# A change to a kernel

A Trainium2 kernel in Tile for eight cores. Each change is traced through the code before it is run; then its result is given, and at the end why.

## The inputs

From the reference program:

~~~python
kernel_name = 'mk_perceiver_d1_seqx_r4_670a15'
~~~

The reference program's inputs, by name, type and shape, before any split over the cores:

~~~text
x: bfloat16 [4, 256, 256]
ctx_1024: bfloat16 [4, 4096, 256]
L0_xattn_w1_w: bfloat16 [256, 256]
L0_xattn_w1_b: bfloat16 [256]
L0_xattn_w2_w: bfloat16 [256, 512]
L0_xattn_w2_b: bfloat16 [256]
L0_attn_q_w: bfloat16 [256, 256]
L0_attn_q_b: bfloat16 [256]
L0_attn_k_w: bfloat16 [256, 256]
L0_attn_k_b: bfloat16 [256]
L0_attn_v_w: bfloat16 [256, 256]
L0_attn_v_b: bfloat16 [256]
L0_attn_o_w: bfloat16 [256, 256]
L0_attn_o_b: bfloat16 [256]
L0_ffn_gate_w: bfloat16 [8, 256]
L0_ffn_wg: bfloat16 [8, 1024, 256]
L0_ffn_wu: bfloat16 [8, 1024, 256]
L0_ffn_wd: bfloat16 [8, 256, 1024]
~~~

## The kernel

This version passes the check below.

~~~python
import ml_dtypes
import numpy as np
from concourse import bass, mybir
from concourse.replica_groups import get_hbm_peer
BF = mybir.dt.bfloat16
F32 = mybir.dt.float32
I32 = mybir.dt.int32
ACTF = mybir.ActivationFunctionType
OP = mybir.AluOpType
AX = mybir.AxisListType
GROUPS = [list(range(8))]
NEG = -1.0e30
CAP = 64
def input_shard_spec():
    pair = ("core_a", "core_b")
    return {
        "x": (pair, None, None),
        "ctx_1024": (pair, "hbm", None),
    }
def kernel(tc, ins, outs):
    nc = tc.nc
    PE = nc.tensor
    V = nc.vector
    A = nc.scalar
    G = nc.gpsimd
    ident_np = np.eye(128, dtype=np.float32)
    tri_np = np.triu(np.ones((128, 128), np.float32), 1)
    iota_np = np.tile(np.arange(1, 129, dtype=np.float32)[None, :], (128, 1))
    parity = (np.arange(128) // 16) % 2
    par_np = np.stack([1 - parity, parity], axis=1).astype(np.float32)
    const_np = np.concatenate([ident_np, tri_np, iota_np, par_np], axis=1).astype(ml_dtypes.bfloat16)
    q = np.arange(128) % 64
    blk = np.arange(128) // 64
    k = np.arange(128)
    ok = (k[None, :] >= q[:, None]) & (k[None, :] <= q[:, None] + 64)
    first = ok & ((blk[:, None] == 1) | (k[None, :] >= 64))
    mask_np = np.where(np.stack([first, ok]), 0.0, NEG).astype(ml_dtypes.bfloat16)
    const_d = nc.inline_tensor(const_np, name="const_tab")
    mask_d = nc.inline_tensor(mask_np, name="mask_tab")
    with (
        tc.tile_pool(name="sb", bufs=1) as sb,
        tc.tile_pool(name="wk", bufs=2) as wk,
        tc.tile_pool(name="pT", bufs=1, space=bass.MemoryType.PSUM) as pT,
    ):
        def T(shape, dt, name):
            return sb.tile(shape, dt, name=name)
        ring = {"lo": 0, "hi": 2}
        def bank(i, name):
            return pT.tile([128, 512], F32, name=name, tag=f"b{i}")
        def ps2(name="s"):
            ring["lo"] = (ring["lo"] + 1) % 4
            return bank((ring["lo"] + 3) % 4, name)
        def ps(name="m"):
            ring["hi"] = (ring["hi"] + 1) % 4
            return bank(4 + (ring["hi"] + 3) % 4, name)
        def pt(name="t"):
            return ps(name)[:].bitcast(BF)
        wgT = T([128, 2, 1024], BF, "wgT")
        wuT = T([128, 2, 1024], BF, "wuT")
        wdT = T([128, 8, 256], BF, "wdT")
        cst = T([128, 386], BF, "cst")
        x_bf = T([128, 2, 256], BF, "x_bf")
        x_all = T([128, 2, 256], BF, "x_all")
        ctx = T([128, 16, 256], BF, "ctx")
        w1n = T([128, 2, 256], BF, "w1n")
        w1T = T([128, 2, 256], BF, "w1T")
        ctxT = T([128, 2, 2048], BF, "ctxT")
        w2T = T([128, 4, 256], BF, "w2T")
        wT = {nm: T([128, 2, 256], BF, "wT_" + nm) for nm in ("q", "k", "v", "o")}
        mask = T([128, 128], BF, "mask")
        wgn = T([128, 8, 256], BF, "wgn")
        wun = T([128, 8, 256], BF, "wun")
        wdn = T([128, 2, 1024], BF, "wdn")
        wsrc = {nm: ins[f"L0_ffn_{nm}"] for nm in ("wg", "wu", "wd")}
        xin = ins["x"][0]
        csrc = ins["ctx_1024"][0]
        cnat = csrc.rearrange("(n p) d -> p n d", p=128)
        def expert_view(nm, e):
            return wsrc[nm][bass.ds(e, 1), :, :].rearrange("a (n p) d -> p (a n) d", p=128)
        with tc.manual_schedule(engines={mybir.EngineType.SP, mybir.EngineType.Activation}):
            nc.sync.dma_start(out=x_all[:], in_=xin.rearrange("(n p) d -> p n d", p=128))
            A.dma_start(out=cst[:], in_=const_d[:, :])
            nc.sync.dma_start(out=w1n[:], in_=ins["L0_xattn_w1_w"].rearrange("(n p) d -> p n d", p=128))
            for i in range(2):
                nc.sync.dma_start_transpose(out=ctxT[:, :, 1024 * i : 1024 * i + 1024], in_=csrc[1024 * i : 1024 * i + 1024, :])
            for i in range(2):
                nc.sync.dma_start(out=ctx[:, 8 * i : 8 * i + 8, :], in_=cnat[:, 8 * i : 8 * i + 8, :])
            nc.sync.dma_start_transpose(out=w2T[:], in_=ins["L0_xattn_w2_w"][:, :])
            for nm in ("q", "k", "v", "o"):
                nc.sync.dma_start_transpose(out=wT[nm][:], in_=ins[f"L0_attn_{nm}_w"][:, :])
            pid = nc.sync.partition_id()
            half = pid % 2
            nc.sync.dma_start(out=mask[:], in_=mask_d[bass.ds(half, 1), :, :].rearrange("a p k -> (a p) k"))
            nc.sync.dma_start(out=wgn[:], in_=expert_view("wg", pid))
            A.preload_act_table_set("natural_log_exp_and_others")
        b1r = T([2, 128], BF, "b1r")
        G.dma_start(out=b1r[:], in_=ins["L0_xattn_w1_b"].rearrange("(n p) -> n p", p=128))
        brow = T([8, 128], BF, "brow")
        b2r = T([1, 256], BF, "b2r")
        obr = T([1, 256], BF, "obr")
        gaten = T([8, 256], BF, "gaten")
        wno = T([128, 2, 256], BF, "wno")
        G.dma_start(out=gaten[:], in_=ins["L0_ffn_gate_w"][:, :])
        for r, nm in ((0, "v"), (2, "q"), (4, "k"), (6, "o")):
            G.dma_start(out=brow[r : r + 2, :], in_=ins[f"L0_attn_{nm}_b"].rearrange("(n p) -> n p", p=128))
        G.dma_start(out=b2r[:], in_=ins["L0_xattn_w2_b"].rearrange("(a n) -> a n", a=1))
        G.dma_start(out=obr[:], in_=ins["L0_attn_o_b"].rearrange("(a n) -> a n", a=1))
        G.dma_start(out=wno[:], in_=ins["L0_attn_o_w"].rearrange("(n p) d -> p n d", p=128))
        ident = cst[:, 0:128]
        tri = cst[:, 128:256]
        iota = cst[:, 256:384]
        ones = T([128, 128], BF, "ones")
        V.memset(ones[:], 1.0)
        one = ones[0:1, :]
        zero = T([128, 512], BF, "zero")
        V.memset(zero[:], 0.0)
        epsb = T([128, 1], F32, "epsb")
        V.memset(epsb[:], 1e-5)
        def tr(dst, src):
            PE.transpose(dst, src, ident[0 : src.shape[0], 0 : src.shape[0]])
        def warm(n, b):
            p = bank(b, "warm")
            for _ in range(n):
                PE.matmul(p[:, 0:512], lhsT=zero[:, 0:128], rhs=zero[:], start=True, stop=True)
        def stats(src, nm):
            st = wk.tile([128, 6], F32, name="st" + nm)
            V.bn_stats(out=st[:], in_=src)
            return st, wk.tile([128, 2], F32, name="mv" + nm), wk.tile([128, 1], F32, name="rs" + nm)
        def inv_std(mv, rs):
            A.activation(rs[:], mv[:, 1:2], ACTF.Ln, bias=epsb[:, 0:1])
            A.activation(rs[:], rs[:], ACTF.Exp, scale=-0.5)
            return mv, rs
        def rstd(src, nm):
            st, mv, rs = stats(src, nm)
            V.bn_aggr(out=mv[:], in_=st[:])
            return inv_std(mv, rs)
        def layernorm(src, dst, nm):
            mv, rs = rstd(src, nm)
            V.tensor_scalar(dst, src, mv[:, 0:1], rs[:, 0:1], OP.subtract, OP.mult)
        h1 = T([128, 2, 256], BF, "h1")
        b1c = T([128, 2], F32, "b1c")
        b1s = T([128, 2], F32, "b1s")
        h1T = T([128, 2, 256], BF, "h1T")
        bfT = T([128, 2, 256], BF, "bfT")
        negm = T([128, 2, 2], F32, "negm")
        ssum = T([128, 2, 2, 2], F32, "ssum")
        negM = T([128, 2], F32, "negM")
        av = T([128, 2, 2], F32, "av")
        cv = T([128, 2, 2], F32, "cv")
        stot = T([128, 2], F32, "stot")
        rtot = T([128, 2], F32, "rtot")
        lse = T([128, 2], F32, "lse")
        own = T([128, 2], F32, "own")
        zA = T([128, 130], F32, "zA")
        zB = T([128, 128], F32, "zB")
        rA = T([128, 130], F32, "rA")
        rB = T([128, 128], F32, "rB")
        zs = {1: zA[:].bitcast(BF)[:, 0:256], 0: zB[:].bitcast(BF)}
        zr = {0: rA[:].bitcast(BF)[:, 0:256], 1: rB[:].bitcast(BF)}
        units = [(1, 0), (1, 1), (0, 0), (0, 1)]
        cps, sps, pr, ptp, prT, ozp, oTt, z0 = {}, {}, {}, {}, {}, {}, {}, {}
        def s_mm(u, c):
            t, kh = units[u]
            sps[u, c] = bank(2 * (u % 2) + c, "s")
            for dc in range(2):
                k0 = 1024 * kh + 512 * c
                PE.matmul(sps[u, c][:], lhsT=bfT[:, dc, t * 128 : t * 128 + 128], rhs=ctxT[:, dc, k0 : k0 + 512], start=dc == 0, stop=dc == 1)
        cm = {}
        def s_max(u, c):
            t, kh = units[u]
            cm[u, c] = wk.tile([128, 1], F32, name=f"cm{c}")
            V.tensor_reduce(cm[u, c][:], sps[u, c][:], AX.X, OP.max, negate=True)
            if c == 1:
                V.tensor_tensor(negm[:, t, kh : kh + 1], cm[u, 0][:], cm[u, 1][:], OP.min)
        def s_exp(u, c):
            t, kh = units[u]
            pr[u, c] = wk.tile([128, 4, 128], BF, name=f"pr{c}")
            A.activation(
                pr[u, c][:].rearrange("p a b -> p (a b)"), sps[u, c][:], ACTF.Exp,
                bias=negm[:, t, kh : kh + 1], accum_out=ssum[:, t, kh, c : c + 1],
            )
        def stats_max(t):
            V.tensor_tensor(negM[:, t : t + 1], negm[:, t, 0:1], negm[:, t, 1:2], OP.min)
            A.activation(av[:, t, :], negm[:, t, :], ACTF.Exp, bias=negM[:, t : t + 1], scale=-1.0)
        def stats_sum(t):
            V.tensor_mul(ssum[:, t], av[:, t, :].unsqueeze(2).to_broadcast([128, 2, 2]), ssum[:, t])
            V.tensor_reduce(stot[:, t : t + 1], ssum[:, t].rearrange("p a b -> p (a b)"), AX.X, OP.add)
        def stats_log(t):
            A.activation(lse[:, t : t + 1], stot[:, t : t + 1], ACTF.Ln)
        def stats_end(t):
            V.reciprocal(rtot[:, t : t + 1], stot[:, t : t + 1])
            V.tensor_scalar_mul(cv[:, t, :], av[:, t, :], rtot[:, t : t + 1])
        def stats_lse(t):
            V.tensor_sub(zA[:, 129 - t : 130 - t], lse[:, t : t + 1], negM[:, t : t + 1])
        def pt_mm(u, c):
            ptp[u, c] = bank(4 + c, "pp")[:].bitcast(BF)
            for j in range(4):
                tr(ptp[u, c][:, j * 128 : j * 128 + 128], pr[u, c][:, j, :])
        def pt_cp(u, c, op):
            prT[u, c] = wk.tile([128, 4, 128], BF, name=f"prT{c}")
            op(prT[u, c][:].rearrange("p a b -> p (a b)"), ptp[u, c][:, 0:512])
        def o_mm(u, dcs=(0, 1)):
            t, kh = units[u]
            if 0 in dcs:
                ozp[u] = bank((6, 7, 6, 2)[u], "oz")
            for dc in dcs:
                for j in range(8):
                    PE.matmul(ozp[u][:, dc * 128 : dc * 128 + 128], lhsT=ctx[:, 8 * kh + j, dc * 128 : dc * 128 + 128], rhs=prT[u, j // 4][:, j % 4, :], start=j == 0, stop=j == 7)
        def o_cp(u, op):
            oTt[u] = wk.tile([128, 2, 128], BF, name="oT")
            op(oTt[u][:].rearrange("p a b -> p (a b)"), ozp[u][:, 0:256])
        def z_mm(u):
            for dc in range(2):
                PE.matmul(ozp[u][:, 256:512], lhsT=oTt[u][:, dc, :], rhs=w2T[:, 2 + dc, :], start=dc == 0, stop=dc == 1)
        def z_out(u):
            t, kh = units[u]
            if kh == 0:
                z0[t] = wk.tile([128, 256], F32, name="z0")
                A.mul(z0[t][:], ozp[u][:, 256:512], cv[:, t, 0:1])
            else:
                V.scalar_tensor_tensor(zs[t], ozp[u][:, 256:512], cv[:, t, 1:2], z0[t][:], OP.mult, OP.add)
        def send(dst, src, stream):
            with tc.collective(replica_groups=GROUPS, shared_outs=[dst[:]], sems=1, stream=stream) as cc:
                (recv,) = cc.sems
                for arm in tc.SwitchCoreId(engines=[mybir.EngineType.Pool], n=128):
                    peer = get_hbm_peer(arm.pa)
                    cc.remote_dma(
                        dst[:], src[:], remote_sem=recv, pid=peer.peer_pid,
                        routing_id=peer.peer_routing_id, dma_engine_mask=peer.peer_dma_mask,
                    )
                cc.wait_inc(recv, 16, acquire=[dst[:]])
        gT = T([128, 2, 8], BF, "gT")
        pm = T([128, 2], F32, "pm")
        bcol = T([128, 8], F32, "bcol")
        bvb = T([128, 8], BF, "bvb")
        bqm = T([128, 2], F32, "bqm")
        obr2 = T([1, 256], BF, "obr2")
        cb = T([128, 2], F32, "cb")
        wp = T([128, 2], F32, "wp")
        wo = T([128, 2], F32, "wo")
        dg = T([128, 3, 128], BF, "dg")
        x1 = T([128, 2, 256], BF, "x1")
        h2 = T([128, 2, 256], BF, "h2")
        h2o = T([128, 2, 128], BF, "h2o")
        h2p = T([128, 2, 64], BF, "h2p")
        QT = T([128, 2, 2, 128], BF, "QT")
        KT = T([128, 2, 192], BF, "KT")
        Va = T([128, 2, 16, 32], BF, "Va")
        G.memset(Va[:], 1.0)
        nm4 = [T([128, 4], BF, f"nm4_{j}") for j in range(4)]
        Pw = [T([128, 4, 128], BF, f"Pw{j}") for j in range(4)]
        PwT = [T([128, 4, 128], BF, f"PwT{j}") for j in range(4)]
        rec = T([128, 16, 1], F32, "rec")
        att = T([128, 16, 16], BF, "att")
        attT = T([128, 2, 128], BF, "attT")
        x2 = T([128, 256], BF, "x2")
        x1T = T([128, 2, 128], BF, "x1T")
        wog = T([128, 2, 2, 8], BF, "wog")
        rowg = T([1, 2, 8], BF, "rowg")
        h3 = T([128, 256], BF, "h3")
        top = T([128, 8], F32, "top")
        sel = T([128, 8], BF, "sel")
        pos = T([128, 8], F32, "pos")
        S0 = [T([128, 4, CAP], BF, f"S0{i}") for i in range(2)]
        nv1 = T([128, 1], F32, "nv1")
        ew = T([128, 8], F32, "ew")
        den = T([128, 1], F32, "den")
        wgt = T([128, 8], F32, "wgt")
        wov = T([128, 8], F32, "wov")
        cntf = T([1, 1], F32, "cntf")
        cnti = T([1, 1], I32, "cnti")
        W0 = T([128, 4, 8, 16], BF, "W0")
        W0T = T([128, 4, 128], BF, "W0T")
        xs = [T([128, 8, CAP], BF, f"xs{i}") for i in range(2)]
        xe = [T([128, 8, CAP], BF, f"xe{i}") for i in range(2)]
        ye = T([128, 4, 256], BF, "ye")
        allr = T([128, 8, 256], BF, "allr")
        gsum = T([8, 1], F32, "gsum")
        gcen = T([8, 256], BF, "gcen")
        gscr = T([8, 256], BF, "gscr")
        def part_mm(k, raw, p):
            src, m = raw[k // 2], k % 2
            for i in range(8):
                if k < 4:
                    tr(p[:, i * 128 : i * 128 + 128], src[:, i, m * 128 : m * 128 + 128])
                else:
                    tr(p[:, i * 128 : i * 128 + 128], src[:, i % 2, (4 * m + i // 2) * 128 : (4 * m + i // 2) * 128 + 128])
        def part_cp(k, dst, p, h, op):
            out, m = dst[k // 2], k % 2
            view = out[:, m, 512 * h : 512 * h + 512] if k < 4 else out[:, 4 * m + 2 * h : 4 * m + 2 * h + 2, :].rearrange("p a b -> p (a b)")
            op(view, p[:, 512 * h : 512 * h + 512])
        eps = {}
        def e_mm(k, b):
            eps[k] = bank(b, "ep")[:].bitcast(BF)
            part_mm(k, (wgn, wun, wdn), eps[k])
        def e_cp(k, h, op):
            part_cp(k, (wgT, wuT, wdT), eps[k], h, op)
        basep = {}
        def make_base(t):
            basep[t] = bank(t, "bs")
            PE.matmul(basep[t][:, 0:256], lhsT=one, rhs=b2r[:], start=True, stop=False)
            PE.matmul(basep[t][:, 0:256], lhsT=ident, rhs=x_bf[:, t, :], start=False, stop=False)
            for dc in range(2):
                PE.matmul(basep[t][:, 0:256], lhsT=h1T[:, dc, t * 128 : t * 128 + 128], rhs=w2T[:, dc, :], start=False, stop=False)
        DV, AC = V.tensor_copy, A.copy
        eng = mybir.EngineType
        with tc.manual_schedule(engines={eng.PE, eng.Activation, eng.DVE}):
            G.tensor_scalar(pm[:], cst[:, 384:386], 0.25, None, OP.mult)
            warm(6, 0)
            vhalf = V.partition_id() % 2
            xd = {0: x_all[:, bass.ds(vhalf, 1), :].rearrange("p a d -> p (a d)"), 1: x_all[:, bass.ds(1 - vhalf, 1), :].rearrange("p a d -> p (a d)")}
            wtr = bank(3, "w1t")[:].bitcast(BF)
            for dc in range(2):
                for n in range(2):
                    tr(wtr[:, dc * 256 + n * 128 : dc * 256 + n * 128 + 128], w1n[:, n, dc * 128 : dc * 128 + 128])
            ln = {1: rstd(xd[1], "a1")}
            A.copy(w1T[:].rearrange("p a b -> p (a b)"), wtr[:, 0:512])
            ln[0] = rstd(xd[0], "a0")
            def h1_out(t):
                V.tensor_scalar(h1[:, t, :], xd[t], ln[t][0][:, 0:1], ln[t][1][:, 0:1], OP.subtract, OP.mult)
            h1_out(1)
            hp, bp = {}, {}
            def bf_tr(t):
                hp[t] = bank(7 - t, "hp")[:].bitcast(BF)
                for dc in range(2):
                    tr(hp[t][:, dc * 128 : dc * 128 + 128], h1[:, t, dc * 128 : dc * 128 + 128])
            def bf_cp(t):
                DV(h1T[:, :, t * 128 : t * 128 + 128], hp[t][:, 0:256].rearrange("p (a b) -> p a b", a=2))
            def bf_mm(t):
                bp[t] = bank(5 - t, "bp")
                for kc in range(2):
                    for dc in range(2):
                        PE.matmul(bp[t][:, kc * 128 : kc * 128 + 128], lhsT=w1T[:, dc, kc * 128 : kc * 128 + 128], rhs=h1T[:, dc, t * 128 : t * 128 + 128], start=dc == 0, stop=dc == 1)
            def bf_out(t):
                for kc in range(2):
                    V.tensor_scalar(bfT[:, kc, t * 128 : t * 128 + 128], bp[t][:, kc * 128 : kc * 128 + 128], b1c[:, kc : kc + 1], 1.0 / 16.0, OP.add, OP.mult)
            A.activation(gscr[:], gaten[:], ACTF.Copy, scale=-1.0 / 256.0, accum_out=gsum[:])
            A.activation(gcen[:], gaten[:], ACTF.Identity, bias=gsum[:, 0:1])
            bf_tr(1)
            tr(hp[1][:, 512:514], b1r[:])
            warm(1, 0)
            bf_cp(1)
            DV(b1c[:], hp[1][:, 512:514])
            V.tensor_scalar_mul(b1s[:], b1c[:], 1.0 / 16.0)
            h1_out(0)
            bf_mm(1)
            bf_tr(0)
            bf_out(1)
            bf_cp(0)
            for t in range(2):
                DV(x_bf[:, t, :], xd[t])
            s_mm(0, 0)
            s_mm(0, 1)
            s_max(0, 0)
            bf_mm(0)
            gcp = bank(6, "gp")[:].bitcast(BF)
            for dc in range(2):
                tr(gcp[:, dc * 8 : 8 + dc * 8], gcen[:, dc * 128 : dc * 128 + 128])
            tr(gcp[:, 16:24], brow[:])
            for kc in range(2):
                A.activation(bfT[:, kc, 0:128], bp[0][:, kc * 128 : kc * 128 + 128], ACTF.Identity, bias=b1s[:, kc : kc + 1], scale=1.0 / 16.0)
            s_max(0, 1)
            s_mm(1, 0)
            s_mm(1, 1)
            s_exp(0, 0)
            s_exp(0, 1)
            A.copy(gT[:].rearrange("p a b -> p (a b)"), gcp[:, 0:16])
            A.copy(bcol[:], gcp[:, 16:24])
            A.copy(bvb[:], gcp[:, 16:24])
            s_max(1, 0)
            s_max(1, 1)
            s_mm(2, 0)
            pt_mm(0, 0)
            s_mm(2, 1)
            pt_mm(0, 1)
            pt_cp(0, 0, DV)
            s_max(2, 0)
            s_exp(1, 0)
            s_exp(1, 1)
            stats_max(1)
            pt_cp(0, 1, DV)
            s_max(2, 1)
            s_mm(3, 0)
            pt_mm(1, 0)
            s_mm(3, 1)
            pt_mm(1, 1)
            o_mm(0)
            s_exp(2, 0)
            s_exp(2, 1)
            pt_cp(1, 0, DV)
            s_max(3, 0)
            s_max(3, 1)
            pt_cp(1, 1, DV)
            o_cp(0, AC)
            make_base(0)
            for buf in (rA[0:1, 0:1], rB[0:1, 0:1], xe[0][0:1, 0, 0:1], xe[1][0:1, 0, 0:1]):
                G.tensor_copy(buf, negm[0:1, 0, 0:1])
            G.tensor_copy(ye[0:1, :, 0], negm[0:1, 0, 0:1].to_broadcast([1, 4]))
            G.tensor_copy(allr[:, 0, 0:1], negm[:, 0, 0:1])
            stats_sum(1)
            stats_max(0)
            z_mm(0)
            pt_mm(2, 0)
            pt_mm(2, 1)
            o_mm(1)
            s_exp(3, 0)
            stats_log(1)
            s_exp(3, 1)
            pt_cp(2, 0, DV)
            pt_cp(2, 1, DV)
            stats_end(1)
            stats_sum(0)
            z_out(0)
            stats_log(0)
            pt_mm(3, 0)
            pt_mm(3, 1)
            o_cp(1, DV)
            stats_lse(1)
            stats_lse(0)
            z_mm(1)
            pt_cp(3, 0, DV)
            z_out(1)
            pt_cp(3, 1, DV)
            stats_end(0)
            send(rA, zA, "pairA")
            for t in range(2):
                V.tensor_sub(own[:, t : t + 1], lse[:, t : t + 1], negM[:, t : t + 1])
            o_mm(2)
            o_cp(2, AC)
            o_mm(3, (0,))
            z_mm(2)
            o_mm(3, (1,))
            z_out(2)
            V.tensor_sub(cb[:], own[:], rA[:, 128:130])
            A.activation(cb[:], cb[:], ACTF.Exp)
            o_cp(3, AC)
            make_base(1)
            z_mm(3)
            V.tensor_scalar(wp[:], cb[:], 1.0e30, 1.0, OP.min, OP.add)
            V.reciprocal(wp[:], wp[:])
            V.tensor_scalar_mul(dg[:, 0, :], ident, wp[:, 0:1])
            A.mul(dg[:, 2, :], ident, wp[:, 1:2])
            V.tensor_scalar(wo[:], wp[:], -1.0, 1.0, OP.mult, OP.add)
            z_out(3)
            send(rB, zB, "pairB")
            for nm, dst in (("wu", wun), ("wd", wdn)):
                G.tensor_copy(dst[0:1, 0, 0:1], rB[0:1, 0:1])
                nc.sync.dma_start(out=dst[:], in_=expert_view(nm, pid))
            A.mul(dg[:, 1, :], ident, wo[:, 1:2])
            PE.matmul(basep[0][:, 0:256], lhsT=dg[:, 0, :], rhs=zr[0], start=False, stop=True)
            PE.matmul(basep[1][:, 0:256], lhsT=dg[:, 1, :], rhs=zs[1], start=False, stop=False)
            rp = bank(7, "rp")
            for dc in range(2):
                for oc in range(2):
                    PE.matmul(rp[:, 256 + dc * 8 : 264 + dc * 8], lhsT=wno[:, oc, dc * 128 : dc * 128 + 128], rhs=gT[:, oc, :], start=oc == 0, stop=oc == 1)
            for dc in range(2):
                PE.matmul(rp[0:1, 0:256], lhsT=bvb[:, dc : dc + 1], rhs=wT["o"][:, dc, :], start=dc == 0, stop=False)
            PE.matmul(rp[0:1, 0:256], lhsT=one[:, 0:1], rhs=obr[:], start=False, stop=True)
            wogp = rp[:, 256:272].rearrange("p (a b) -> p a b", a=2)
            PE.matmul(basep[1][:, 0:256], lhsT=dg[:, 2, :], rhs=zr[1], start=False, stop=True)
            A.copy(wog[:, 0], wogp)
            A.copy(obr2[:], rp[0:1, 0:256])
            sb_ = []
            def w_mask():
                sb_.append(bank((3, 4, 5, 2)[len(sb_)], "sw")[:])
                PE.matmul(sb_[-1], lhsT=ident, rhs=mask[:].unsqueeze(1).to_broadcast([128, 4, 128]), start=True, stop=True)
            w_mask()
            w_mask()
            V.scalar_tensor_tensor(x1[:, 0, :], zs[0], wo[:, 0:1], basep[0][:, 0:256], OP.mult, OP.add)
            ln = {0: rstd(x1[:, 0, :], "b0")}
            ln[1] = rstd(basep[1][:, 0:256], "b1")
            V.tensor_scalar(h2[:, 0, :], x1[:, 0, :], ln[0][0][:, 0:1], ln[0][1][:, 0:1], OP.subtract, OP.mult)
            V.tensor_sub(wog[:, 1], wogp, wog[:, 0])
            V.tensor_scalar_mul(bqm[:], pm[:], bcol[:, 3:4])
            xp = bank(0, "xp")[:].bitcast(BF)
            for dc in range(2):
                tr(xp[:, dc * 128 : dc * 128 + 128], x1[:, 0, dc * 128 : dc * 128 + 128])
            e_mm(0, 5)
            hp = bank(6, "hp")[:].bitcast(BF)
            for dc in range(2):
                tr(hp[:, dc * 128 : dc * 128 + 128], h2[:, 0, dc * 128 : dc * 128 + 128])
            A.copy(h2o[:].rearrange("p a b -> p (a b)"), hp[:, 0:256])
            kp1 = bank(2, "kp")
            rg = kp1[:, 256:264]
            for dc in range(2):
                PE.matmul(rg[0:1], lhsT=bvb[:, 6 + dc : 7 + dc], rhs=gT[:, dc, :], start=dc == 0, stop=False)
            for dc in range(2):
                for hl in range(2):
                    PE.matmul(rg[0:1], lhsT=bvb[:, dc : dc + 1], rhs=wog[:, hl, dc, :], start=False, stop=dc + hl == 2)
            A.copy(rowg[:, 0], rg[0:1])
            V.tensor_scalar(h2[:, 1, :], basep[1][:, 0:256], ln[1][0][:, 0:1], ln[1][1][:, 0:1], OP.subtract, OP.mult)
            V.tensor_sub(rowg[:, 1], rg[0:1], rowg[:, 0])
            qp = [bank((7, 1)[c], "qp") for c in range(2)]
            def q_mm(c):
                for dc in range(2):
                    PE.matmul(qp[c][:, 0:128], lhsT=wT["q"][:, dc, c * 128 : c * 128 + 128], rhs=h2o[:, dc, :], start=dc == 0, stop=dc == 1)
            q_mm(0)
            for dc in range(2):
                tr(xp[:, 256 + dc * 128 : 384 + dc * 128], h2[:, 1, dc * 128 : dc * 128 + 128])
            q_mm(1)
            A.copy(x1T[:].rearrange("p a b -> p (a b)"), xp[:, 0:256])
            V.tensor_copy(h2p[:], xp[:, 256:512].rearrange("p (a b) -> p a b", a=2)[:, :, 64:128])
            vp = bank(6, "vp")
            for dc in range(2):
                PE.matmul(vp[:, 256:512], lhsT=h2o[:, dc, :], rhs=wT["v"][:, dc, :], start=dc == 0, stop=dc == 1)
            kp = [bank(0, "kp"), kp1]
            for c in (1, 0):
                for a, b, src in ((64, 192, h2o), (0, 64, h2p)):
                    for dc in range(2):
                        PE.matmul(kp[c][:, a:b], lhsT=wT["k"][:, dc, c * 128 : c * 128 + 128], rhs=src[:, dc, :], start=dc == 0, stop=dc == 1)
            for e in range(2):
                V.tensor_scalar(QT[:, 0, e, :], qp[0][:, 0:128], bcol[:, 2:3], pm[:, e : e + 1], OP.add, OP.mult)
                A.activation(QT[:, 1, e, :], qp[1][:, 0:128], ACTF.Identity, bias=bqm[:, e : e + 1], scale=pm[:, e : e + 1])
            V.tensor_scalar_add(KT[:, 0, :], kp[0][:, 0:192], bcol[:, 4:5])
            A.activation(KT[:, 1, :], kp[1][:, 0:192], ACTF.Identity, bias=bcol[:, 5:6])
            for r0, src in ((0, h2p[:]), (64, h2o[:, :, 0:64])):
                for dc in range(2):
                    PE.matmul(vp[r0 : r0 + 64, 0:256], lhsT=src[:, dc, :], rhs=wT["v"][:, dc, :], start=dc == 0, stop=dc == 1)
            def w_score(j):
                for c in range(2):
                    for e in range(2):
                        for sq in range(2):
                            PE.matmul(
                                sb_[j][sq * 64 : sq * 64 + 64, (2 * c + e) * 128 : (2 * c + e) * 128 + 128],
                                lhsT=QT[32 * j : 32 * j + 32, c, e, sq * 64 : sq * 64 + 64],
                                rhs=KT[32 * j : 32 * j + 32, c, sq * 64 : sq * 64 + 128],
                                start=False, stop=True, skip_group_check=True,
                            )
            for sq in range(2):
                A.copy(Va[:, sq, :, 0:16], vp[:, sq * 256 : sq * 256 + 256].rearrange("p (h d) -> p h d", d=16))
            e_cp(0, 0, DV)
            e_cp(0, 1, DV)
            w_score(0)
            w_score(1)
            w_mask()
            w_score(2)
            w_mask()
            w_score(3)
            def w_sub(j):
                PE.matmul(sb_[j], lhsT=ident, rhs=nm4[j][:].unsqueeze(2).to_broadcast([128, 4, 128]), start=False, stop=True, skip_group_check=True)
            def w_max(j):
                V.tensor_reduce(nm4[j][:], sb_[j].rearrange("p (g n) -> p g n", g=4), AX.X, OP.max, negate=True)
            def w_exp(j):
                A.activation(Pw[j][:].rearrange("p a b -> p (a b)"), sb_[j], ACTF.Exp)
            def w_tr(j, b, op):
                p = bank(b, "wpt")[:].bitcast(BF)
                for g in range(4):
                    tr(p[:, g * 128 : g * 128 + 128], Pw[j][:, g, :])
                op(PwT[j][:].rearrange("p a b -> p (a b)"), p[:, 0:512])
            def w_pv(j):
                for g in range(4):
                    hd = 8 * (g // 2) + 2 * j + g % 2
                    for sq in range(2):
                        PE.matmul(po[sq * 64 : sq * 64 + 64, hd, 0:17], lhsT=PwT[j][:, g, sq * 64 : sq * 64 + 64], rhs=Va[:, sq, hd, 0:17], start=True, stop=True)
            for j in range(4):
                w_max(j)
            e_mm(1, 7)
            w_sub(0)
            e_cp(1, 0, AC)
            w_exp(0)
            px = bank(6, "px")
            PE.matmul(px[:, 0:256], lhsT=ident, rhs=x1[:, 0, :], start=True, stop=False)
            PE.matmul(px[:, 0:256], lhsT=one, rhs=obr2[:], start=False, stop=False)
            w_sub(1)
            w_exp(1)
            w_sub(2)
            w_exp(2)
            w_tr(0, 0, V.tensor_copy)
            w_sub(3)
            w_exp(3)
            e_cp(1, 1, DV)
            w_tr(1, 1, V.tensor_copy)
            po = bank(7, "pw")[:].rearrange("p (h d) -> p h d", d=32)
            w_pv(0)
            w_tr(2, 0, V.tensor_copy)
            w_pv(1)
            w_tr(3, 1, V.tensor_copy)
            pl = bank(3, "pl")
            for dc in range(2):
                PE.matmul(pl[:, 0:8], lhsT=x1T[:, dc, :], rhs=gT[:, dc, :], start=dc == 0, stop=False)
            for hl in range(2):
                PE.matmul(pl[:, 0:8], lhsT=one, rhs=rowg[:, hl, :], start=False, stop=False)
            w_pv(2)
            w_pv(3)
            e_mm(2, 4)
            e_cp(2, 0, AC)
            e_cp(2, 1, AC)
            e_mm(3, 5)
            V.reciprocal(rec[:], po[:, :, 16:17])
            V.tensor_mul(att[:], po[:, :, 0:16], rec[:].to_broadcast([128, 16, 16]))
            ap_ = bank(0, "ap")[:].bitcast(BF)
            for dc in range(2):
                tr(ap_[:, dc * 128 : dc * 128 + 128], att[:].rearrange("p h d -> p (h d)")[:, dc * 128 : dc * 128 + 128])
            V.tensor_copy(attT[:].rearrange("p a b -> p (a b)"), ap_[:, 0:256])
            warm(1, 2)
            for dc in range(2):
                for hl in range(2):
                    PE.matmul(pl[:, 0:8], lhsT=attT[:, dc, :], rhs=wog[:, hl, dc, :], start=False, stop=dc + hl == 2)
            for dc in range(2):
                PE.matmul(px[:, 0:256], lhsT=attT[:, dc, :], rhs=wT["o"][:, dc, :], start=False, stop=dc == 1)
            V.max(out=top[:], in_=pl[:, 0:8])
            V.tensor_scalar(sel[:], pl[:, 0:8], top[:, 1:2], None, OP.is_ge)
            pc = bank(7, "pc")
            PE.matmul(pc[:, 0:8], lhsT=tri, rhs=sel[:], start=True, stop=True)
            st3, mv3, rs3 = stats(px[:, 0:256], "c")
            A.copy(x2[:], px[:, 0:256])
            V.bn_aggr(out=mv3[:], in_=st3[:])
            ln3 = inv_std(mv3, rs3)
            e_cp(3, 0, AC)
            e_cp(3, 1, AC)
            e_mm(4, 4)
            warm(2, 2)
            V.scalar_tensor_tensor(pos[:], pc[:, 0:8], 1.0, sel[:], OP.add, OP.mult)
            dp = {(hc, hh): bank((0, 1, 6, 5)[2 * hh + hc], "dp") for hh in range(2) for hc in range(2)}
            def slots(hh):
                V.tensor_tensor(
                    S0[hh][:], iota[:, 0:CAP].unsqueeze(1).to_broadcast([128, 4, CAP]),
                    pos[:, 4 * hh : 4 * hh + 4].unsqueeze(2).to_broadcast([128, 4, CAP]), OP.is_equal,
                )
            e_cp(4, 0, AC)
            slots(0)
            V.tensor_scalar(h3[:], x2[:], ln3[0][:, 0:1], ln3[1][:, 0:1], OP.subtract, OP.mult)
            slots(1)
            for hh in range(2):
                for hc in range(2):
                    PE.matmul(dp[hc, hh][:, 0:256], lhsT=h3[:, hc * 128 : hc * 128 + 128], rhs=S0[hh][:].rearrange("p e s -> p (e s)"), start=True, stop=True)
            for hc in range(2):
                for hh in range(2):
                    (V.tensor_copy, A.copy)[hh](xs[hc][:, 4 * hh : 4 * hh + 4, :].rearrange("p e s -> p (e s)"), dp[hc, hh][:, 0:256])
            PE.matmul(pc[0:1, 16:24], lhsT=ones[:, 0:1], rhs=sel[:], start=True, stop=True)
            V.tensor_scalar(nv1[:], top[:, 0:1], ln3[1][:, 0:1], -1.0, OP.mult, OP.mult)
            A.activation(ew[:], pl[:, 0:8], ACTF.Exp, bias=nv1[:, 0:1], scale=ln3[1][:, 0:1])
            A.preload_act_table_set("silu_and_others")
            e_cp(4, 1, AC)
            e_mm(5, 2)
            e_cp(5, 0, V.tensor_copy)
            e_cp(5, 1, V.tensor_copy)
            warm(1, 0)
            V.tensor_reduce(cntf[:], pc[0:1, 16:24], AX.X, OP.max)
            V.tensor_copy(cnti[:], cntf[:])
            V.tensor_mul(wgt[:], ew[:], sel[:])
            V.tensor_reduce(den[:], wgt[:], AX.X, OP.add)
            V.reciprocal(den[:], den[:])
            V.tensor_scalar_mul(wgt[:], wgt[:], den[:, 0:1])
            V.tensor_scalar(wov[:], pos[:], float(CAP), None, OP.is_gt)
            V.tensor_mul(wov[:], wov[:], wgt[:])
            for hh in range(2):
                V.tensor_mul(
                    W0[:, :, 4 * hh : 4 * hh + 4, :].rearrange("p c e s -> p e c s"), S0[hh][:].rearrange("p e (c s) -> p e c s", s=16),
                    wgt[:, 4 * hh : 4 * hh + 4].unsqueeze(2).unsqueeze(3).to_broadcast([128, 4, 4, 16]),
                )
        for hc in range(2):
            with tc.collective(replica_groups=GROUPS, shared_outs=[xe[hc][:]], sems=1, stream=f"disp{hc}") as cc:
                (recv,) = cc.sems
                inc = cc.remote_dma_broadcast_einops(xe[hc][:], xs[hc][:], remote_sem=recv, rearrange="R p S f -> S p R f")
                cc.wait_inc(recv, inc, acquire=[xe[hc][:]])
        hid = T([128, 8, 512], BF, "hid")
        with tc.manual_schedule(engines={eng.PE, eng.Activation, eng.DVE}):
            for ic in range(8):
                pg, pu = (ps2("g")[:], ps2("u")[:]) if ic % 2 == 0 else (ps("g")[:], ps("u")[:])
                order = [(hc, i) for hc in range(2) for i in range(2)] if ic == 0 else [(hc, i) for i in range(2) for hc in range(2)]
                for hc, i in order:
                    w, dst = ((wgT, pg), (wuT, pu))[i]
                    PE.matmul(dst, lhsT=w[:, hc, ic * 128 : ic * 128 + 128], rhs=xe[hc][:].rearrange("p r (c s) -> p c r s", s=16), start=hc == 0, stop=hc == 1)
                sg = wk.tile([128, 512], BF, name="sg")
                A.activation(sg[:], pg, ACTF.Silu)
                V.tensor_mul(hid[:, ic, :], sg[:], pu)
        ys = T([128, 4, 256], BF, "ys")
        with tc.manual_schedule(engines={eng.PE, eng.Activation, eng.DVE}):
            for c in range(4):
                p = ps()
                for ic in range(8):
                    PE.matmul(p[:, 0:256], lhsT=hid[:, ic, 128 * c : 128 * c + 128], rhs=wdT[:, ic, :], start=ic == 0, stop=ic == 7)
                (V.tensor_copy, A.copy, A.copy, V.tensor_copy)[c](ys[:, c, :], p[:, 0:256])
            wtp = bank(0, "t")[:].bitcast(BF)
            for c in range(4):
                tr(wtp[:, c * 128 : c * 128 + 128], W0[:, c].rearrange("p e s -> p (e s)"))
            A.copy(W0T[:].rearrange("p a b -> p (a b)"), wtp[:, 0:512])
        fp = [bank(1 + h, "fin") for h in range(2)]
        for k, (a, b) in enumerate(((0, 2), (2, 3), (3, 4))):
            part = ye[:, a:b, :]
            with tc.collective(replica_groups=GROUPS, shared_outs=[part], sems=1, stream=f"ret{k}") as cc:
                (recv,) = cc.sems
                inc = cc.remote_dma_broadcast_einops(part, ys[:, a:b, :], remote_sem=recv, rearrange="R (S p) c f -> S (R p) c f")
                cc.wait_inc(recv, inc, acquire=[part])
        cnt = nc.values_load(cnti[0:1, 0:1], engines=[eng.PE, eng.Activation, eng.DVE, eng.SP, eng.Pool], min_val=0, max_val=128)
        with tc.If(cnt > CAP):
            h3T2 = T([128, 2, 128], BF, "h3T2")
            acc = T([128, 256], F32, "acc")
            V.tensor_copy(acc[:], x2[:])
            p = pt()
            for dc in range(2):
                tr(p[:, dc * 128 : dc * 128 + 128], h3[:, dc * 128 : dc * 128 + 128])
            V.tensor_copy(h3T2[:].rearrange("p a b -> p (a b)"), p[:, 0:256])
            with tc.For_i(0, 8, 1) as e:
                raw = {}
                for nm, shape in (("wg", [128, 8, 256]), ("wu", [128, 8, 256]), ("wd", [128, 2, 1024])):
                    raw[nm] = wk.tile(shape, BF, name="raw_" + nm)
                    nc.sync.dma_start(out=raw[nm][:], in_=expert_view(nm, e))
                gt = wk.tile([128, 2, 1024], BF, name="ov_g")
                ut = wk.tile([128, 2, 1024], BF, name="ov_u")
                dt_ = wk.tile([128, 8, 256], BF, name="ov_d")
                for k in range(6):
                    p = pt("ep")
                    part_mm(k, (raw["wg"], raw["wu"], raw["wd"]), p)
                    part_cp(k, (gt, ut, dt_), p, 0, V.tensor_copy)
                    part_cp(k, (gt, ut, dt_), p, 1, A.copy)
                hd_ = wk.tile([128, 8, 128], BF, name="ov_h")
                for ic in range(8):
                    pg, pu = ps("g"), ps("u")
                    for w, dst in ((gt, pg), (ut, pu)):
                        for hc in range(2):
                            PE.matmul(dst[:, 0:128], lhsT=w[:, hc, ic * 128 : ic * 128 + 128], rhs=h3T2[:, hc, :], start=hc == 0, stop=hc == 1)
                    sg = wk.tile([128, 128], BF, name="ov_s")
                    A.activation(sg[:], pg[:, 0:128], ACTF.Silu)
                    V.tensor_mul(hd_[:, ic, :], sg[:], pu[:, 0:128])
                p = ps()
                for ic in range(8):
                    PE.matmul(p[:, 0:256], lhsT=hd_[:, ic, :], rhs=dt_[:, ic, :], start=ic == 0, stop=ic == 7)
                V.scalar_tensor_tensor(acc[:], p[:, 0:256], wov[:, bass.ds(e, 1)], acc[:], OP.mult, OP.add)
            V.tensor_copy(x2[:], acc[:])
        fin = T([128, 256], BF, "fin")
        with tc.manual_schedule(engines={eng.PE, eng.Activation, eng.DVE}):
            for h in range(2):
                PE.matmul(fp[h][:, 0:128], lhsT=ident, rhs=x2[:, 128 * h : 128 * h + 128], start=True, stop=False)
            for c in range(4):
                for h in range(2):
                    PE.matmul(fp[h][:, 0:128], lhsT=W0T[:, c, :], rhs=ye[:, c, 128 * h : 128 * h + 128], start=False, stop=c == 3)
            V.tensor_copy(fin[:, 0:128], fp[0][:, 0:128])
            A.copy(fin[:, 128:256], fp[1][:, 0:128])
        osrc = outs[0][:, :, :].flatten().rearrange("(r p f) -> p r f", r=8, p=128)
        parts = []
        for k, (a, b) in enumerate(((0, 32), (32, 64), (64, 96), (96, 128))):
            part = allr[a:b]
            with tc.collective(replica_groups=GROUPS, shared_outs=[part], sems=1, stream=f"gath{k}") as cc:
                (recv,) = cc.sems
                inc = cc.remote_dma_broadcast_einops(part, fin[a:b, :], remote_sem=recv, repeat="R p f -> S p R f")
                cc.wait_inc(recv, inc, acquire=[part])
            parts.append((a, b, part))
        with tc.manual_schedule(engines={eng.SP}):
            for a, b, part in parts:
                nc.sync.dma_start(out=osrc[a:b], in_=part)
~~~

## The check

Each version is built for the chip and then run in the instruction-level simulator with its race detector on. The run must end, and the outputs must be finite and agree with the reference within bounds. A version can fail by a data race, a semaphore race, a deadlock, NaN or inf, wrong values, a read of memory that it has not written, or a refusal by the build. The simulator fills memory that was never written with NaN and refuses most reads of bytes that still belong to an earlier tile. Tile gives a tile its slot at its first write; tiles of one tag take their slots in the order in which the code first writes them, while other ready work may be reordered; a deadlock over slots is found when the kernel is built. The race detector takes semaphore waits and drains, with what follows from them, as order. Queue order serves between TensorE's matmuls and transposes, except in the row-tile case below; on another engine it does not order a compute instruction's write after an earlier compute instruction's read, whatever the distance. It also counts as data races, when nothing orders them, two engines on one PSUM bank and 32-partition quadrant, reads included; two matmuls from different row tiles of one tiling mode into one bank and quadrant; and two Pool instructions in which different Q7 cores both read or both write the same 16 partitions, the cores being counted from each operand's start partition. A wait on an engine's compute instruction covers its earlier compute instructions. Most reads of SBUF or PSUM bytes last written under another tensor's name are refused, padding included.

## Change 1, to the kernel above

~~~diff
--- before.py
+++ after.py
@@ -472,11 +472,10 @@
             V.tensor_scalar(h2[:, 0, :], x1[:, 0, :], ln[0][0][:, 0:1], ln[0][1][:, 0:1], OP.subtract, OP.mult)
             V.tensor_sub(wog[:, 1], wogp, wog[:, 0])
             V.tensor_scalar_mul(bqm[:], pm[:], bcol[:, 3:4])
-            xp = bank(0, "xp")[:].bitcast(BF)
-            for dc in range(2):
-                tr(xp[:, dc * 128 : dc * 128 + 128], x1[:, 0, dc * 128 : dc * 128 + 128])
+            hp = bank(6, "hp")[:].bitcast(BF)
+            for dc in range(2):
+                tr(hp[:, 256 + dc * 128 : 384 + dc * 128], x1[:, 0, dc * 128 : dc * 128 + 128])
             e_mm(0, 5)
-            hp = bank(6, "hp")[:].bitcast(BF)
             for dc in range(2):
                 tr(hp[:, dc * 128 : dc * 128 + 128], h2[:, 0, dc * 128 : dc * 128 + 128])
             A.copy(h2o[:].rearrange("p a b -> p (a b)"), hp[:, 0:256])
@@ -488,6 +487,7 @@
                 for hl in range(2):
                     PE.matmul(rg[0:1], lhsT=bvb[:, dc : dc + 1], rhs=wog[:, hl, dc, :], start=False, stop=dc + hl == 2)
             A.copy(rowg[:, 0], rg[0:1])
+            A.copy(x1T[:].rearrange("p a b -> p (a b)"), hp[:, 256:512])
             V.tensor_scalar(h2[:, 1, :], basep[1][:, 0:256], ln[1][0][:, 0:1], ln[1][1][:, 0:1], OP.subtract, OP.mult)
             V.tensor_sub(rowg[:, 1], rg[0:1], rowg[:, 0])
             qp = [bank((7, 1)[c], "qp") for c in range(2)]
@@ -495,11 +495,11 @@
                 for dc in range(2):
                     PE.matmul(qp[c][:, 0:128], lhsT=wT["q"][:, dc, c * 128 : c * 128 + 128], rhs=h2o[:, dc, :], start=dc == 0, stop=dc == 1)
             q_mm(0)
-            for dc in range(2):
-                tr(xp[:, 256 + dc * 128 : 384 + dc * 128], h2[:, 1, dc * 128 : dc * 128 + 128])
+            xp = bank(0, "xp")[:].bitcast(BF)
+            for dc in range(2):
+                tr(xp[:, dc * 128 : dc * 128 + 128], h2[:, 1, dc * 128 : dc * 128 + 128])
             q_mm(1)
-            A.copy(x1T[:].rearrange("p a b -> p (a b)"), xp[:, 0:256])
-            V.tensor_copy(h2p[:], xp[:, 256:512].rearrange("p (a b) -> p a b", a=2)[:, :, 64:128])
+            V.tensor_copy(h2p[:], xp[:, 0:256].rearrange("p (a b) -> p a b", a=2)[:, :, 64:128])
             vp = bank(6, "vp")
             for dc in range(2):
                 PE.matmul(vp[:, 256:512], lhsT=h2o[:, dc, :], rhs=wT["v"][:, dc, :], start=dc == 0, stop=dc == 1)
@@ -529,7 +529,7 @@
             for sq in range(2):
                 A.copy(Va[:, sq, :, 0:16], vp[:, sq * 256 : sq * 256 + 256].rearrange("p (h d) -> p h d", d=16))
             e_cp(0, 0, DV)
-            e_cp(0, 1, DV)
+            e_cp(0, 1, AC)
             w_score(0)
             w_score(1)
             w_mask()
@@ -554,38 +554,39 @@
                         PE.matmul(po[sq * 64 : sq * 64 + 64, hd, 0:17], lhsT=PwT[j][:, g, sq * 64 : sq * 64 + 64], rhs=Va[:, sq, hd, 0:17], start=True, stop=True)
             for j in range(4):
                 w_max(j)
-            e_mm(1, 7)
             w_sub(0)
-            e_cp(1, 0, AC)
             w_exp(0)
             px = bank(6, "px")
             PE.matmul(px[:, 0:256], lhsT=ident, rhs=x1[:, 0, :], start=True, stop=False)
             PE.matmul(px[:, 0:256], lhsT=one, rhs=obr2[:], start=False, stop=False)
             w_sub(1)
             w_exp(1)
+            w_tr(0, 0, V.tensor_copy)
             w_sub(2)
             w_exp(2)
-            w_tr(0, 0, V.tensor_copy)
+            w_tr(1, 1, V.tensor_copy)
             w_sub(3)
             w_exp(3)
-            e_cp(1, 1, DV)
-            w_tr(1, 1, V.tensor_copy)
             po = bank(7, "pw")[:].rearrange("p (h d) -> p h d", d=32)
             w_pv(0)
             w_tr(2, 0, V.tensor_copy)
             w_pv(1)
-            w_tr(3, 1, V.tensor_copy)
             pl = bank(3, "pl")
             for dc in range(2):
                 PE.matmul(pl[:, 0:8], lhsT=x1T[:, dc, :], rhs=gT[:, dc, :], start=dc == 0, stop=False)
             for hl in range(2):
                 PE.matmul(pl[:, 0:8], lhsT=one, rhs=rowg[:, hl, :], start=False, stop=False)
+            w_tr(3, 1, V.tensor_copy)
             w_pv(2)
+            e_mm(1, 4)
+            e_cp(1, 0, AC)
+            e_cp(1, 1, AC)
             w_pv(3)
-            e_mm(2, 4)
+            e_mm(2, 5)
             e_cp(2, 0, AC)
             e_cp(2, 1, AC)
-            e_mm(3, 5)
+            e_mm(3, 2)
+            e_cp(3, 0, AC)
             V.reciprocal(rec[:], po[:, :, 16:17])
             V.tensor_mul(att[:], po[:, :, 0:16], rec[:].to_broadcast([128, 16, 16]))
             ap_ = bank(0, "ap")[:].bitcast(BF)
@@ -603,10 +604,9 @@
             pc = bank(7, "pc")
             PE.matmul(pc[:, 0:8], lhsT=tri, rhs=sel[:], start=True, stop=True)
             st3, mv3, rs3 = stats(px[:, 0:256], "c")
+            V.bn_aggr(out=mv3[:], in_=st3[:])
             A.copy(x2[:], px[:, 0:256])
-            V.bn_aggr(out=mv3[:], in_=st3[:])
             ln3 = inv_std(mv3, rs3)
-            e_cp(3, 0, AC)
             e_cp(3, 1, AC)
             e_mm(4, 4)
             warm(2, 2)
@@ -617,12 +617,11 @@
                     S0[hh][:], iota[:, 0:CAP].unsqueeze(1).to_broadcast([128, 4, CAP]),
                     pos[:, 4 * hh : 4 * hh + 4].unsqueeze(2).to_broadcast([128, 4, CAP]), OP.is_equal,
                 )
-            e_cp(4, 0, AC)
             slots(0)
+            slots(1)
             V.tensor_scalar(h3[:], x2[:], ln3[0][:, 0:1], ln3[1][:, 0:1], OP.subtract, OP.mult)
-            slots(1)
-            for hh in range(2):
-                for hc in range(2):
+            for hc in range(2):
+                for hh in range(2):
                     PE.matmul(dp[hc, hh][:, 0:256], lhsT=h3[:, hc * 128 : hc * 128 + 128], rhs=S0[hh][:].rearrange("p e s -> p (e s)"), start=True, stop=True)
             for hc in range(2):
                 for hh in range(2):
@@ -631,18 +630,19 @@
             V.tensor_scalar(nv1[:], top[:, 0:1], ln3[1][:, 0:1], -1.0, OP.mult, OP.mult)
             A.activation(ew[:], pl[:, 0:8], ACTF.Exp, bias=nv1[:, 0:1], scale=ln3[1][:, 0:1])
             A.preload_act_table_set("silu_and_others")
-            e_cp(4, 1, AC)
             e_mm(5, 2)
-            e_cp(5, 0, V.tensor_copy)
-            e_cp(5, 1, V.tensor_copy)
             warm(1, 0)
+            e_cp(4, 0, DV)
             V.tensor_reduce(cntf[:], pc[0:1, 16:24], AX.X, OP.max)
+            e_cp(4, 1, DV)
+            V.tensor_mul(wgt[:], ew[:], sel[:])
             V.tensor_copy(cnti[:], cntf[:])
-            V.tensor_mul(wgt[:], ew[:], sel[:])
+            V.tensor_scalar(wov[:], pos[:], float(CAP), None, OP.is_gt)
             V.tensor_reduce(den[:], wgt[:], AX.X, OP.add)
+            e_cp(5, 0, DV)
             V.reciprocal(den[:], den[:])
+            e_cp(5, 1, DV)
             V.tensor_scalar_mul(wgt[:], wgt[:], den[:, 0:1])
-            V.tensor_scalar(wov[:], pos[:], float(CAP), None, OP.is_gt)
             V.tensor_mul(wov[:], wov[:], wgt[:])
             for hh in range(2):
                 V.tensor_mul(
~~~

### Trace

**Step 1. The hunks.**
- Hunk 1: `hp` (tag b6) is made earlier and also takes the x1 transposes in bf16 columns 256:512. The b0 tile `xp` no longer starts here.
- Hunk 2: the copy into `x1T` now reads `hp[:, 256:512]`, after the `rowg[:, 0]` copy.
- Hunk 3: `xp` (b0) starts after `q_mm(0)` and holds only the h2[:, 1] transposes in 0:256. `h2p` reads 0:256.
- Hunk 4: `e_cp(0, 1)` goes from DVE to ACT (b5).
- Hunk 5: `e_mm(1, 7)` becomes `e_mm(1, 4)`, later. `e_mm(2, 4)` becomes `e_mm(2, 5)`. `e_mm(3, 5)` becomes `e_mm(3, 2)`. The `w_tr` calls move, and `e_cp(3, 0, AC)` is pulled up.
- Hunk 6: `bn_aggr` goes before the x2 copy. `e_cp(3, 0)` leaves this place; `e_cp(3, 1, AC)` stays after `inv_std`.
- Hunk 7: `e_cp(4, 0)` is removed here, `slots(1)` precedes h3, and the dispatch matmuls loop hc outermost.
- Hunk 8: the `e_cp(4, *)` and `e_cp(5, *)` copies run on DVE, interleaved with the weight arithmetic.

**Step 2. Bank 6 with two transposed tensors.** Does an ACT read of `hp` meet a PE write, or is a half unwritten? PE writes 256:512 (x1), then the e_mm(0) transposes in b5, then 0:256 (h2). ACT's h2o copy follows both sets, and the x1T copy follows the rg matmuls. Each transpose writes 128 contiguous even-aligned bf16 elements, so every element lands at its own address as the Trainium skill's PSUM page requires. The next b6 tile is `vp`. Its first write must wait for the x1T copy, which needs from PE only the `hp` transposes and rg matmuls, all issued earlier. There is no cycle, and x1T is written before `pl` reads it.

**Step 3. Bank 0.** The earlier b0 tile is `basep[0]`, last read by the x1 `scalar_tensor_tensor`. `xp` is first written by the h2[:, 1] transposes after `q_mm(0)`. h2[:, 1] is written on DVE before that and needs only `basep[1]`. h2p reads `xp[:, 0:256]` viewed as [128, 2, 128] and keeps 64:128, both halves written. `kp[0]` then takes b0 after the h2p copy. This place holds.

**Step 4. `e_cp(0, 0, DV)` and `e_cp(0, 1, AC)`.** Two engines read bank 5, and the PSUM page counts two reads in one bank and quadrant as a collision. Both accesses are to one tile, `eps[0]`, and Tile serializes any same-bank pair of two engines within a tensor, so ACT waits for DVE. DVE's copy needs only e_mm(0). The third `w_mask` (b5) waits for both copies, and neither needs a later PE instruction.

**Step 5. Window attention order.** Is there a cycle among `w_sub`, `w_exp` and `w_tr`? PE runs w_sub(0), px twice, w_sub(1), tr(0) in b0, w_sub(2), tr(1) in b1, w_sub(3). tr(0) waits for w_exp(0), which needs w_sub(0), and tr(1) waits for w_exp(1), which needs w_sub(1). Both w_subs are earlier on PE. `po` takes b7 after `qp[0]`, whose readers are the QT writes on DVE. w_tr(2, 0) and w_tr(3, 1) wait for the PwT[0] and PwT[1] copies. `pl` takes b3 after w_exp(0). All of this drains.

**Step 6. Expert transposes in banks 4, 5 and 2.** The `sb_` tiles sit in banks 3, 4, 5, 2.
- e_mm(1, 4) follows w_exp(1), the last reader of sb_[1].
- e_mm(2, 5) follows w_exp(2).
- e_mm(3, 2) follows w_exp(3).

Their starts are satisfied. The ends need checking, since every tag has `bufs=1`:
- eps[1] in b4 is read by `e_cp(1, 0, AC)` and `e_cp(1, 1, AC)`, both directly after. The next b4 tile is e_mm(4, 4), later.
- eps[2] in b5 is read by two ACT copies directly after. The next b5 tile is dp[1, 1].
- eps[3] in b2 is read by `e_cp(3, 0, AC)` directly after e_mm(3, 2), and by `e_cp(3, 1, AC)` only after `ln3 = inv_std(mv3, rs3)`.

**Step 7. Who writes b2 next?** Between hunks 5 and 6 the code is unchanged. After the attT copy stands `warm(1, 2)`, whose body is `p = bank(b, "warm")` followed by `PE.matmul(p[:, 0:512], ...)`. That is a new b2 tile, first written before `e_cp(3, 1, AC)` is reached. Before the change e_mm(3) was in b5, so b2 held nothing pending at this warm. Can the slot be free here? A tile's release depends on all its accessors, and `e_cp(3, 1)` is an accessor of eps[3]. So the warm matmul waits for `e_cp(3, 1)` on ACT.

**Step 8. What does `e_cp(3, 1)` wait for?** The block is under `manual_schedule` for PE, Activation and DVE, so these queues follow the code. ACT after e_cp(3, 0) holds:
- `A.copy(x2[:], px[:, 0:256])`
- the Ln and Exp of `inv_std`, on `mv3`
- `e_cp(3, 1, AC)`

The x2 copy reads px, whose last writers are the matmuls with `lhsT=attT[:, dc, :], rhs=wT["o"]`, stop at dc == 1. On PE they come after `warm(1, 2)`:
- e_mm(3, 2)
- ap_ transposes
- warm(1, 2)
- four pl matmuls
- two px matmuls
- pc

The circle is warm(1, 2) → release of eps[3] → e_cp(3, 1) on ACT → x2 copy earlier on ACT → px matmuls on PE → warm(1, 2) earlier on PE. The Ln closes it a second time through bn_stats of px. ACT and DVE are strict FIFO, and on PE the TensorE page allows only weight loads to be pulled ahead, matmuls staying in program order. Nothing breaks the circle.

**Step 9. Is there a second b2 slot, or another placement?** The pool is `tile_pool(name="pT", bufs=1, ...)` and the tag is `f"b{i}"`, so b2 is one bank. The circle stands on every schedule, and a slot deadlock is found when the kernel is built.

**Step 10. Remaining places.** `warm(2, 2)` comes after e_cp(3, 1) and e_mm(5, 2) after that warm, so these are in order. eps[4] in b4 is read by DVE after the xs copies, and no b4 tile is written between. Dispatch matmuls need h3 and both S0 tiles, all written on DVE earlier; swapping the loops changes only order. `wov` is computed from `pos` before its multiply with the scaled `wgt`. `wgt` is written from ew and sel before `den`. Both e_cp(5, *) copies follow e_mm(5, 2). `bn_aggr` before the x2 copy needs only st3. None of these fails.

**Step 11. Forecast.** One fault was found and it is certain: moving e_mm(3) to bank 2 while its second copy stays behind `inv_std` makes the untouched `warm(1, 2)` wait for a release that cannot come until after it. No data race or wrong value can be met earlier, since the slot cycle should be reported at build time. The expectation is a deadlock.

Verdict before the run: it deadlocks (chance of passing: 3 in 100).

### Result

The version deadlocked.

~~~text
concourse.bass_interp.DeadlockException: Deadlock detected!
Tile warm_1080 (needed by I-1081, InstMatmult from kernel.py::124) is waiting for a slot of tag 'b2' of pool 'pT' (bufs=1); all of that tag's slots are held by ep_1064.
If the tiles on a line above must be live at the same time, raise bufs= for their tag or give some of them another tag.
Core 0, ins I-1082, InstMatmult from kernel.py::599 deadlocked waiting for instruction I-1081, InstMatmult from kernel.py::124 to start in instruction I-1082
Core 0, ins I-1083, InstMatmult from kernel.py::599 deadlocked waiting for instruction I-1082, InstMatmult from kernel.py::599 to start in instruction I-1083
Core 0, ins I-1084, InstMatmult from kernel.py::599 deadlocked waiting for instruction I-1083, InstMatmult from kernel.py::599 to start in instruction I-1084
Core 0, ins I-1086, InstMatmult from kernel.py::601 deadlocked waiting for instruction I-1085, InstMatmult from kernel.py::599 to start in instruction I-1086
Core 0, ins I-1087, InstMatmult from kernel.py::601 deadlocked waiting for instruction I-1086, InstMatmult from kernel.py::601 to start in instruction I-1087
Core 0, ins I-1088, InstMax from kernel.py::602 deadlocked waiting for instruction I-1085, InstMatmult from kernel.py::599 to complete in instruction I-1088
Core 0, ins I-1089, InstTensorScalarPtr from kernel.py::603 deadlocked waiting for instruction I-1088, InstMax from kernel.py::602 to complete in instruction I-1089
Core 0, ins I-1091, InstMatmult from kernel.py::605 deadlocked waiting for instruction I-1089, InstTensorScalarPtr from kernel.py::603 to complete in instruction I-1091
Core 0, ins I-1091, InstMatmult from kernel.py::605 deadlocked waiting for instruction I-1087, InstMatmult from
~~~

## Trying a fix

Steps 7 and 8 found this fault: warm_1080, first written by I-1081, is `warm(1, 2)`, and ep_1064 is `eps[3]`, which `e_mm(3, 2)` put in b2. A repair can give that warm a slot whose readers do not wait for later PE work. Tag b4 does, and the changed order stays.

~~~diff
--- before.py
+++ after.py
@@ -594,5 +594,5 @@
                 tr(ap_[:, dc * 128 : dc * 128 + 128], att[:].rearrange("p h d -> p (h d)")[:, dc * 128 : dc * 128 + 128])
             V.tensor_copy(attT[:].rearrange("p a b -> p (a b)"), ap_[:, 0:256])
-            warm(1, 2)
+            warm(1, 4)
             for dc in range(2):
                 for hl in range(2):
~~~

The two copies of `eps[1]`, the tile that holds b4, precede `e_cp(3, 0, AC)` on ACT and need only earlier PE work, so the warm starts. `e_mm(4, 4)` then takes b4 behind an unread tile, and `warm(2, 2)` waits for `e_cp(3, 1, AC)`, whose px matmuls are already issued. No bytes are added. The remaining risk is a fault later in the reordered block that the build deadlock hid; the other bank handovers appear sound. Chance of passing: 91 in 100.

The patched version passed the check.

The run confirms that another tag for this one warm-up matmul ends the deadlock, and that the reordered block hid no second fault from the check; the patched version was not run on a chip. The patch cures the fault and gives up no part of the change: the warm-up matmul stays in place and now depends on the readers of `eps[1]`. Moving `e_cp(3, 1, AC)` up beside `e_cp(3, 0, AC)` is another place to mend, which no run tested.

## Why change 1 failed

The deciding rule is that Tile frees a slot only when all accessors of its tile are done, and with `bufs=1` the next tile of the tag has nowhere else to go. It comes from Tile's slot allocation, and the message shows the slot still held. The circle through ACT is read from the code. Before the change the part 3 tile was in `b5`, and `b2` had no unread tile at `warm(1, 2)`.

On a chip. The build stops while the instructions are being ordered, so no program exists and nothing reaches a chip.

The trace in hindsight. Steps 6 to 9 decided it, and they hold: step 6 found that `e_cp(3, 1, AC)` stays late, step 7 found the reuse of `b2`, step 8 closed the circle, and step 9 ruled out a second slot. The message confirms the tag, the holder and the waiting matmul.

The first result does not settle the races and values closed in steps 2 to 5 and 10, since the build stopped first. The patched version keeps all those lines and passed the check with them.

To carry over. When a change moves a tile to another single-slot tag, find the next first write of that tag, in untouched lines and warm-up matmuls too, and check that no accessor of the moved tile waits on work queued behind that write.
